# A change to a kernel

A Trainium2 kernel in raw Bass. Each change is traced through the code before it is run; then its result is given, and at the end why.

## The inputs

The reference program's inputs, by name, type and shape:

~~~text
x: float32 [8, 512, 256]
ctx_512: float32 [8, 1024, 128]
L0_attn_conv_w: float32 [256, 1, 3, 3]
L0_attn_pe_w: float32 [256, 256]
L0_attn_qkv_w: float32 [768, 256]
L0_attn_out_w: float32 [256, 256]
L0_xattn_Wk: float32 [256, 256]
L0_xattn_bk: float32 [256]
L0_xattn_Wq: float32 [256, 256]
L0_xattn_bq: float32 [256]
L0_xattn_Wv: float32 [256, 256]
L0_xattn_bv: float32 [256]
L0_xattn_Wck: float32 [128, 256]
L0_xattn_bck: float32 [256]
L0_xattn_Wcq: float32 [256, 256]
L0_xattn_bcq: float32 [256]
L0_xattn_Wcv: float32 [128, 256]
L0_xattn_bcv: float32 [256]
L0_xattn_Wp: float32 [256, 256]
L0_xattn_bp: float32 [256]
L0_ffn_signatures_raw: float32 [64, 256]
L0_ffn_knot_values: float32 [8]
L0_ffn_temperature: float32 [1]
L0_ffn_compress_w1: float32 [256, 64]
L0_ffn_compress_b1: float32 [64]
L0_ffn_compress_w2: float32 [64, 2]
L0_ffn_compress_b2: float32 [2]
L0_ffn_spline_w1: float32 [64, 2, 16]
L0_ffn_spline_b1: float32 [64, 16]
L0_ffn_spline_w2: float32 [64, 16, 1]
L0_ffn_spline_b2: float32 [64, 1]
L0_ffn_directions: float32 [64, 256]
L0_ffn_norm_gamma: float32 [256]
L0_ffn_norm_beta: float32 [256]
L0_ffn_output_scale: float32 [1]
~~~

## The kernel

This version passes the check below. Parts that the changes do not touch are left out, as marked.

~~~python
import concourse.bass as bass
from concourse import mybir
from contextlib import ExitStack
class Steps:
    def __init__(self, sem, per_batch, b):
        self.sem, self.per_batch, self.b, self.n = sem, per_batch, b, 0
    def mark(self, instruction):
        instruction.then_inc(self.sem, 1)
        self.n += 1
    def wait(self, engine):
        engine.wait_ge(self.sem, self.b * self.per_batch + self.n)
    def end(self):
        assert self.n == self.per_batch, (self.n, self.per_batch)
def decoder_layer(nc, x, xT, ctxT, conv_w, peT, qkvT, outT, Wk, bk, Wq, bq, Wv, bv, Wck, bck, Wcq, bcq,
                  Wcv, bcv, Wp, bp, signatures, knots, temperature, cw1, cb1, cw2, cb2, sw1, sb1, sw2, sb2,
                  directions, gamma, beta, output_scale, out):
    fp32 = mybir.dt.float32
    bf16 = mybir.dt.bfloat16
    ALU = mybir.AluOpType
    ACT = mybir.ActivationFunctionType
    AX = mybir.AxisListType
    B, S, D = x.shape
    CC, SC = ctxT.shape[1:]
    H, HD, P = 16, 16, 128
    KD = D // P
    NT = S // P
    NC = SC // P
    RH = S // H
    TILES = signatures.shape[0]
    CL, TPC = 8, TILES // 8
    NK = knots.shape[0]
    HID = cw1.shape[1]
    G = sw1.shape[2]
    SCALE = 1.0 / HD ** 0.5
    SHIFT = 6 * HD
    ROWS = SHIFT + 3
    QPART = (0, 0, 0, 1, 1, 2)
    KPART = (0, 1, 2, 0, 1, 0)
    MASKED = -1.0e30
    EPS = 1e-5
    ST = CL + TILES
    T_W1 = D
    T_B1 = T_W1 + 2 * G
    T_W2 = T_B1 + G
    T_B2 = T_W2 + G
    TABLE = T_B2 + 1
    SELF, CROSS = 0, 1
    GROUP = 32
    ROUNDS = [[(CROSS, 0, 0), (CROSS, 1, 1), (CROSS, 2, 2), (SELF, 0, 3)],
              [(CROSS, 3, 0), (CROSS, 4, 1), (CROSS, 5, 2), (SELF, 1, 3)],
              [(CROSS, 6, 0), (CROSS, 7, 1), (SELF, 2, 3), (SELF, 3, 3)]]
    GROUP_TILES = [[(k, t) for r in ROUNDS for k, t, g in r if g == group] for group in range(4)]
    UNITS = 10
    FIRST = 1
    PV_FIRST = 5
    DVE_STEPS = 104
    SIG_STEPS = 20
    POOL_STEPS = 4
    ctx = ExitStack()
    with ctx:
        def sb(name, shape, dt=fp32):
            return ctx.enter_context(nc.sbuf_tensor(name, shape, dt))
        def sem(name):
            return ctx.enter_context(nc.semaphore(name))
# ... lines 65 to 102 left out
        q_self, k_self = sb("q_self", [P, H, S], bf16), sb("k_self", [P, H, S], bf16)
        q_cross, k_cross = sb("q_cross", [P, H, S], bf16), sb("k_cross", [P, H, SC], bf16)
# ... lines 105 to 110 left out
        work = sb("work", [P, 6144])
# ... lines 112 to 116 left out
        max_cross = sb("max_cross", [P, NT])
        max_rest = sb("max_rest", [P, 2, 2, NT])
        max_parts = sb("max_parts", [P, 2, NT, 3], bf16)
        rec = sb("rec", [P, NT, 2])
        stats, mv = sb("stats", [P, NT, 6]), sb("mv", [P, NT, 2])
        ln_var, ln_r = sb("ln_var", [P, NT]), sb("ln_r", [P, NT])
        s1 = work[:, 0:2048].bitcast(bf16).rearrange("p (a t n) -> p a t n", a=2, t=NT)
        e1 = work[:, 2048:4096].bitcast(bf16).rearrange("p (a t n) -> p a t n", a=2, t=NT)
        p1T = work[:, 4096:5120].bitcast(bf16).rearrange("p (t n) -> p t n", t=4)
        parts = work[:, 0:1536].bitcast(bf16).rearrange("p (a s n) -> p a s n", a=2, s=3)
        rest = work[:, 1536:2560].rearrange("p (a n) -> p a n", a=2)
        pT_self = [w.rearrange("p (t n) -> p t n", t=NT) for w in (work[:, 0:2048], shared[:])]
        pT_cross = work[:, 2048:6144].rearrange("p (t n) -> p t n", t=NC)
        N = NT * ST
        def piece(i, n, t=NT):
            return work[:, 512 * i:512 * i + n].rearrange("p (t n) -> p t n", t=t)
        gate_in, low, frac, knot_at, step_at, seg = (work[:, 512 * i:512 * i + N] for i in range(6))
        gates = piece(0, N)
        c_eq, c_pick, l_eq, l_pick, sel = (piece(6, 5 * NT * CL)[:, :, CL * i:CL * (i + 1)] for i in range(5))
        sel_all = piece(7, NT * TILES)
# ... lines 137 to 145 left out
        bank = ctx.enter_context(nc.psum_tensor("bank", [P, 8, 512], fp32))
        def bankb(i, n=1):
            return bank[:, i:i + n, :].rearrange("p a n -> p (a n)").bitcast(bf16)
        waited = {e: sem(f"waited_{n}") for n, e in (("pe", nc.tensor), ("dve", nc.vector), ("pool", nc.gpsimd), ("sp", nc.sync))}
        w_in, x_in, xn_in, ctx_in = sem("w_in"), sem("x_in"), sem("xn_in"), sem("ctx_in")
        const_ready, init_step = sem("const_ready"), sem("init_step")
# ... lines 152 to 156 left out
        s1_mm, s1_evac, s1_neg, e1_ready = sem("s1_mm"), sem("s1_evac"), sem("s1_neg"), sem("e1_ready")
        n1_step, p1_ready, p1_tr, p1_evac = sem("n1_step"), sem("p1_ready"), sem("p1_tr"), sem("p1_evac")
        o1_mm, o1_evac = sem("o1_mm"), sem("o1_evac")
        feat_tr, feat_evac = sem("feat_tr"), sem("feat_evac")
        out_mm, res_done = sem("out_mm"), sem("res_done")
        ln_stats, ln_rstd, ln_done = sem("ln_stats"), sem("ln_rstd"), sem("ln_done")
        pj_mm, pj_hi, pj_rest, pj_mid, pj_parts = (sem(n) for n in ("pj_mm", "pj_hi", "pj_rest", "pj_mid", "pj_parts"))
        stack_in = [sem("stack_in_self"), sem("stack_in_cross")]
        qk1_out = [sem(f"qk1_out{i}") for i in range(4)]
        parts_out = [sem("parts_out0"), sem("parts_out1")]
        vj_mm, vj_evac = sem("vj_mm"), sem("vj_evac")
        s_mm, max_done = sem("s_mm"), sem("max_done")
        cross_max, q1_ready = sem("cross_max"), sem("q1_ready")
        parts_ready = [sem("parts_self"), sem("parts_cross")]
        max_tr = [sem("max_tr_self"), sem("max_tr_cross")]
        max_rows, m_step = sem("max_rows"), sem("m_step")
        sT_mm, pT_ready = sem("sT_mm"), sem("pT_ready")
        pv_mm, pv_evac, v_ready, v_pad, o_mm = (sem(n) for n in ("pv_mm", "pv_evac", "v_ready", "v_pad", "o_mm"))
        y_step, y_done = sem("y_step"), sem("y_done")
        route_mm, gelu_in, gelu_done, comp_mm = sem("route_mm"), sem("gelu_in"), sem("gelu_done"), sem("comp_mm")
# ... lines 177 to 179 left out
        def own_wait(engine):
            engine.sem_inc(waited[engine], 1)
        def wide(w):
            return w.rearrange("(k p) n -> p k n", p=P)
# ... lines 184 to 188 left out
                   (bp_row[:], bp.partition_broadcast(P)), (gamma_row[:], gamma.partition_broadcast(P)),
                   (beta_row[:], beta.partition_broadcast(P)), (sig_raw[:], signatures),
                   (knot_row[:], knots.partition_broadcast(P)), (temp[:, 0:1], temperature.partition_broadcast(P)),
                   (scale_col[:], output_scale.partition_broadcast(P)), (cw1_sb[:], wide(cw1)),
                   (cb1_col[:], cb1.rearrange("(p o) -> p o", o=1)), (cw2_sb[:], cw2),
                   (cb2_row[:], cb2.partition_broadcast(P)), (table[:, 0:D], directions),
                   (table[:, T_W1:T_B1], sw1.rearrange("t i g -> t (i g)")), (table[:, T_B1:T_W2], sb1),
                   (table[:, T_W2:T_B2], sw2.rearrange("t g o -> t (g o)")), (table[:, T_B2:TABLE], sb2)]
        W_IN = 16 * len(weights)
        unit_list = [(q_self, 0, 0, QPART), (q_self, 1, 0, QPART), (k_self, 0, 0, KPART), (k_self, 1, 0, KPART),
                     (q_cross, 0, 0, QPART), (q_cross, 1, 0, QPART), (k_cross, 0, 0, KPART), (k_cross, 1, 0, KPART),
                     (k_cross, 0, S, KPART), (k_cross, 1, S, KPART)]
        unit_bias = [bq_col, bq_col, bk_col, bk_col, bcq_col, bcq_col, bck_col, bck_col, bck_col, bck_col]
        STACK_IN = (16 * 6 * 4, 16 * 6 * (UNITS - 4))
        qk_dram = nc.dram_tensor("qk_dram", (2 * KD, P, S), bf16, kind="Internal").ap()
        parts_dram = nc.dram_tensor("parts_dram", (UNITS, 3, P, S), bf16, kind="Internal").ap()
        block = ctx.enter_context(nc.Block())
        @block.sync
        def _(sp):
            for primed in (qk1_in, out_dma):
                sp.sem_inc(primed, FIRST)
            for dst, src in weights:
                sp.dma_start(dst, src).then_inc(w_in, 16)
            with sp.Fori(0, B) as b:
                sp.wait_ge(conv_done, FIRST + b * KD)
                sp.wait_ge(const_ready, 1)
                for k in range(KD):
                    sp.dma_start(xT_pad[:, k, 1:S + 1], xT[b, k * P:(k + 1) * P, :]).then_inc(x_in, 16)
                sp.wait_ge(vj_mm, FIRST + b * (NT + NC))
                own_wait(nc.sync)
                sp.wait_ge(pj_mm, FIRST + b * UNITS)
                own_wait(nc.sync)
                sp.dma_start(ctx_sb[:], ctxT[b]).then_inc(ctx_in, 16)
                sp.wait_ge(ln_done, FIRST + b * 4)
                sp.dma_start(x_res[:], x[b].rearrange("(t p) d -> p t d", p=P)).then_inc(xn_in, 16)
                sp.wait_ge(sT_mm, FIRST + b * H * 8)
                own_wait(nc.sync)
                sp.wait_ge(s_mm, FIRST + b * H * 12)
                own_wait(nc.sync)
                for i in range(2 * KD):
                    sp.wait_ge(qk_evac, b * 2 * KD + i + 1)
                    sp.dma_start(qk_dram[i], qk_nat[:, i, :]).then_inc(qk1_out[i], 16)
                for i in range(2 * KD):
                    sp.wait_ge(qk1_out[i], b * 16 + 16)
                    dst = (q1_chunks if i < KD else k1T)[0:HD, 8 * (i % KD):8 * (i % KD) + 8, :]
                    sp.dma_start(dst, qk_dram[i].rearrange("(c j) s -> j c s", j=HD)).then_inc(qk1_in, 16)
                sp.wait_ge(s1_mm, (b + 1) * H * NT)
                own_wait(nc.sync)
                for u in range(UNITS + 1):
                    if u < UNITS:
                        sp.wait_ge(pj_parts, b * UNITS + u + 1)
                        sp.dma_start(parts_dram[u].rearrange("s p n -> p s n"), parts[:, u % 2]).then_inc(parts_out[u % 2], 16)
                    if u > 0:
                        stack, m, c0, which = unit_list[u - 1]
                        sp.wait_ge(parts_out[(u - 1) % 2], (b * (UNITS // 2) + (u - 1) // 2 + 1) * 16)
                        for r, part in enumerate(which):
                            dst = stack[HD * r:HD * (r + 1), 8 * m:8 * m + 8, c0:c0 + S]
                            src = parts_dram[u - 1, part].rearrange("(h j) s -> j h s", j=HD)
                            sp.dma_start(dst, src).then_inc(stack_in[SELF if u <= 4 else CROSS], 16)
                sp.wait_ge(ln_done, FIRST + 4 * (b + 1))
                sp.dma_start(out[b].rearrange("(t p) d -> p t d", p=P), y_sb[:]).then_inc(out_dma, 16)
            sp.wait_ge(out_dma, FIRST + 16 * B)
        @block.gpsimd
        def _(pool):
            for primed in (parts_ready[SELF], parts_ready[CROSS]):
                pool.sem_inc(primed, FIRST)
            n = [0]
            def init(ins):
                ins.then_inc(init_step, 1)
                n[0] += 1
                pool.wait_ge(init_step, n[0])
# ... lines 260 to 284 left out
            init(nc.gpsimd.memset(k_cross[SHIFT:P, :, :], -1.0))
            nc.gpsimd.memset(work[:, 0:1], 0.0).then_inc(const_ready, 1)
            with pool.Fori(0, B) as b:
                def rstd(k):
                    pool.wait_ge(ln_stats, b * 16 + 4 * k + 4)
                    own_wait(nc.gpsimd)
                    nc.gpsimd.tensor_scalar(ln_var[:], mv[:, :, 1], EPS, None, ALU.add).then_inc(pool_step, 1)
                    pool.wait_ge(pool_step, b * POOL_STEPS + k + 1)
                    nc.gpsimd.tensor_tensor(ln_r[:], ln_var[:], minus_half[:], ALU.pow).then_inc(ln_rstd, 1)
                pool.wait_ge(v_evac, b * 2 + 2)
                own_wait(nc.gpsimd)
                for q in range(4):
                    for a in range(4):
                        src = v_nat[RH * q:RH * (q + 1), :, :].rearrange("p g (t a j) -> p g t a j", t=4, a=4)[:, :, :, a, :]
                        dst = v1[RH * a:RH * (a + 1), :, :, :].rearrange("p (g q) t j -> p g q t j", q=4)[:, :, q]
                        nc.gpsimd.tensor_copy(dst, src).then_inc(v1_ready, 1)
                pool.wait_ge(qk1_in, FIRST + (b + 1) * 16 * 2 * KD)
                own_wait(nc.gpsimd)
# ... lines 303 to 305 left out
                rstd(0)
                pool.wait_ge(pj_mm, FIRST + (b + 1) * UNITS)
                own_wait(nc.gpsimd)
                pool.wait_ge(vj_mm, FIRST + (b + 1) * (NT + NC))
                own_wait(nc.gpsimd)
                for p in range(2):
                    nc.gpsimd.memset(v_head[p][:, :, HD + 1:], 0.0).then_inc(v_pad, 1)
                pool.wait_ge(vj_evac, (b + 1) * (NT + NC))
                own_wait(nc.gpsimd)
                with pool.Fori(0, H // 2) as i:
                    for p in range(2):
                        h = i * 2 + p
                        u = b * H + h
                        for kind in (SELF, CROSS):
# ... lines 320 to 327 left out
                            part = max_parts[:, kind, :, :]
                            nc.gpsimd.tensor_copy(part[:, :, 0], top_row[:]).then_inc(m_step, 1)
                            pool.wait_ge(m_step, step + 1)
                            nc.gpsimd.tensor_tensor(max_rest[:, kind, 0, :], top_row[:], part[:, :, 0], ALU.subtract).then_inc(m_step, 1)
                            pool.wait_ge(m_step, step + 2)
                            own_wait(nc.gpsimd)
                            nc.gpsimd.tensor_copy(part[:, :, 1], max_rest[:, kind, 0, :]).then_inc(m_step, 1)
                            pool.wait_ge(m_step, step + 3)
                            nc.gpsimd.tensor_tensor(part[:, :, 2], max_rest[:, kind, 0, :], part[:, :, 1], ALU.subtract).then_inc(parts_ready[kind], 1)
                        pool.wait_ge(pv_mm, PV_FIRST + 4 * u - 4)
                        own_wait(nc.gpsimd)
                        nc.gpsimd.tensor_copy(v_head[p][:, :, 0:HD + 1], v_all[:, :, h, :]).then_inc(v_ready, 1)
                for k in range(1, 4):
                    rstd(k)
        @block.scalar
        def _(act):
            for primed in (p1_evac,):
                act.sem_inc(primed, FIRST)
            act.wait_ge(w_in, W_IN)
            act.wait_ge(const_ready, 1)
            with act.Fori(0, B) as b:
                for i in range(2 * KD):
                    act.wait_ge(qk_mm, b * 2 * KD + i + 1)
                    if i == 0:
                        act.wait_ge(qk1_in, FIRST + b * 16 * 2 * KD)
                    nc.scalar.copy(qk_nat[:, i, :], bank[:, 2 + i, :]).then_inc(qk_evac, 1)
                def exp1(h, p):
                    u = b * H + h
                    act.wait_ge(s1_neg, u + 1)
                    if not (isinstance(h, int) and h == 0):
                        act.wait_ge(p1_ready, FIRST + 4 * u - 4)
                    for t in range(NT):
                        nc.scalar.activation(e1[:, p, t, :], s1[:, p, t, :], ACT.Exp, bias=neg1[:, p, t:t + 1],
                                             scale=SCALE, accum_out=den1[:, p, t:t + 1]).then_inc(e1_ready, 1)
                def evac1(h):
                    u = b * H + h
                    act.wait_ge(p1_tr, FIRST + u + 1)
                    act.wait_ge(o1_mm, FIRST + u)
                    for i in range(2):
                        nc.scalar.copy(p1T[:, 2 * i:2 * i + 2, :].rearrange("p a n -> p (a n)"), bankb(4 + i)).then_inc(p1_evac, 1)
                exp1(0, 0)
                with act.Fori(0, H // 2 - 1) as i:
# ... lines 370 to 372 left out
                        evac1(h - 1)
                exp1(H - 1, 1)
                evac1(H - 2)
                evac1(H - 1)
                def features(k, dst, src):
                    act.wait_ge(feat_tr, b * 4 + k + 1)
                    nc.scalar.copy(dst[:].rearrange("p k n -> p (k n)"), src).then_inc(feat_evac, 1)
                features(0, featA, bankb(7))
                features(1, featB, bank[:, 2:4, :].rearrange("p a n -> p (a n)"))
                for u in range(UNITS):
                    _, m, _, _ = unit_list[u]
                    act.wait_ge(pj_mm, FIRST + b * UNITS + u + 1)
                    if u < 2:
                        act.wait_ge(pv_mm, PV_FIRST + b * 4 * H)
                    else:
                        act.wait_ge(parts_out[u % 2], (b * (UNITS // 2) + u // 2) * 16)
                    nc.scalar.activation(parts[:, u % 2, 0, :], bank[:, 4 + u % 4, :], ACT.Identity,
                                         bias=unit_bias[u][:, m:m + 1], scale=1.0).then_inc(pj_hi, 1)
                    act.wait_ge(pj_rest, b * UNITS + u + 1)
                    nc.scalar.copy(parts[:, u % 2, 1, :], rest[:, u % 2, :]).then_inc(pj_mid, 1)
                def probabilities(kind, h, p):
                    n = b * H + h
                    for u in range(4):
                        act.wait_ge(sT_mm, FIRST + n * 8 + 4 * kind + u + 1)
                        c = 2 + 2 * (u % 2)
                        if kind == SELF:
                            nc.scalar.activation(pT_self[p][:, u, P * u:S], bank[:, c, 0:S - P * u], ACT.Exp,
                                                 scale=SCALE).then_inc(pT_ready, 1)
                        else:
                            nc.scalar.activation(pT_cross[:, 2 * u:2 * u + 2, :], bank[:, c:c + 2, :], ACT.Exp,
                                                 scale=SCALE).then_inc(pT_ready, 1)
                def groups(h):
                    act.wait_ge(pv_mm, PV_FIRST + (b * H + h) * 4 + 4)
                    nc.scalar.copy(o_groups, bank[:, 6, :]).then_inc(pv_evac, 1)
                def head(h, p):
                    probabilities(SELF, h, p)
                    groups(h - 1)
                    probabilities(CROSS, h, p)
# ... lines 411 to 418 left out
                features(3, featB, bank[:, 4:6, :].rearrange("p a n -> p (a n)"))
                act.wait_ge(route_mm, b + 1)
                nc.scalar.activation(gate_in.rearrange("p (t n) -> p t n", t=NT), bank[:, 6, 0:N].rearrange("p (t n) -> p t n", t=NT),
                                     ACT.Exp, scale=temp[:, 2:3]).then_inc(gate_exp, 1)
                act.wait_ge(gelu_in, b + 1)
                nc.scalar.activation(hT, bank[0:HID, 7, :], ACT.Gelu, bias=cb1_col[:, 0:1], scale=1.0).then_inc(gelu_done, 1)
                act.wait_ge(comp_b, b + 1)
                nc.scalar.activation(comp, comp_in, ACT.Tanh).then_inc(comp_done, 1)
                act.wait_ge(expert_tr, b + 1)
                nc.scalar.copy(expertT, bank[0:TILES, 5, :]).then_inc(expert_evac, 1)
        @block.vector
        def _(dve):
# ... lines 431 to 436 left out
            def link(ins):
                ins.then_inc(sig_ready, 1)
                setup[0] += 1
                dve.wait_ge(sig_ready, setup[0])
# ... lines 441 to 445 left out
            SIG_NAT = setup[0]
# ... lines 447 to 460 left out
            with dve.Fori(0, B) as b:
                st = Steps(dve_step, DVE_STEPS, b)
                def do(ins):
                    st.mark(ins)
                    st.wait(dve)
                def layernorm(k, src, dst):
                    for t in range(NT):
                        st.mark(nc.vector.bn_stats(stats[:, t, :], src[:, t, :]))
                    st.wait(dve)
                    own_wait(nc.vector)
                    for t in range(NT):
                        nc.vector.bn_aggr(mv[:, t, :], stats[:, t, :]).then_inc(ln_stats, 1)
                    dve.wait_ge(ln_stats, b * 16 + 4 * k + 4)
                    dve.wait_ge(ln_rstd, b * 4 + k + 1)
                    for t in range(NT):
                        ins = nc.vector.tensor_scalar(dst[:, t, :], src[:, t, :], mv[:, t, 0:1], ln_r[:, t:t + 1],
                                                      ALU.subtract, ALU.mult)
                        if t < NT - 1:
                            st.mark(ins)
                        else:
                            ins.then_inc(ln_done, 1)
                    st.wait(dve)
                    dve.wait_ge(ln_done, FIRST + b * 4 + k + 1)
                dve.wait_ge(x_in, b * 16 * KD + 16 * KD)
                for k in range(KD):
# ... lines 486 to 488 left out
                    nc.vector.scalar_tensor_tensor(featA[:, k, :], xT_pad[:, k, 2:S + 2], conv_sb[:, k, 2:3],
                                                   featA[:, k, :], ALU.mult, ALU.add).then_inc(conv_done, 1)
                dve.wait_ge(conv_done, FIRST + b * KD + KD)
                for k in range(KD):
                    dve.wait_ge(pe_mm, b * KD + k + 1)
                    nc.vector.tensor_tensor(featB[:, k, :], bank[:, k, :], featA[:, k, :], ALU.add).then_inc(xs_ready, 1)
                for i in range(2):
                    dve.wait_ge(v_mm, b * 2 + i + 1)
                    nc.vector.tensor_copy(v_nat[:, 2 * i:2 * i + 2, :].rearrange("p a n -> p (a n)"), bank[:, 6 + i, :]).then_inc(v_evac, 1)
                def scores1(h, p):
                    u = b * H + h
                    if not (isinstance(h, int) and h == 0):
                        dve.wait_ge(p1_tr, FIRST + u - 1)
                    for t in range(NT):
                        dve.wait_ge(s1_mm, u * 4 + t + 1)
                        nc.vector.tensor_scalar(s1[:, p, t, :], bank[:, t, :], 1.0, None, ALU.mult, ALU.max,
                                                accum_out=max1[:, p, t:t + 1]).then_inc(s1_evac, 1)
                    dve.wait_ge(s1_evac, u * 4 + 4)
                    nc.vector.tensor_scalar(neg1[:, p, :], max1[:, p, :], -SCALE, None, ALU.mult).then_inc(s1_neg, 1)
                def norm1(h, p):
                    u = b * H + h
                    dve.wait_ge(e1_ready, u * 4 + 4)
                    nc.vector.tensor_copy(denb1[:, p, :], den1[:, p, :]).then_inc(n1_step, 1)
                    dve.wait_ge(n1_step, u * 2 + 1)
                    nc.vector.reciprocal(rden1[:, p, :], denb1[:, p, :]).then_inc(n1_step, 1)
                    dve.wait_ge(n1_step, u * 2 + 2)
                    for t in range(NT):
                        nc.vector.tensor_scalar(s1[:, p, t, :], e1[:, p, t, :], rden1[:, p, t:t + 1], None,
                                                ALU.mult).then_inc(p1_ready, 1)
                def out1(h):
                    u = b * H + h
                    dve.wait_ge(o1_mm, FIRST + u + 1)
                    nc.vector.tensor_copy(o_nat[:, :, bass.ts(h, HD)],
                                          bank[:, 6, 0:NT * HD].rearrange("p (t j) -> p t j", t=NT)).then_inc(o1_evac, 1)
                scores1(0, 0)
                scores1(1, 1)
# ... lines 525 to 533 left out
                out1(H - 1)
                dve.wait_ge(xn_in, b * 16 + 16)
                for i in range(2):
                    dve.wait_ge(out_mm, b * 4 + i + 1)
                    nc.vector.tensor_tensor(x_res[:, 2 * i:2 * i + 2, :].rearrange("p a n -> p (a n)"),
                                            x_res[:, 2 * i:2 * i + 2, :].rearrange("p a n -> p (a n)"), bank[:, i, :],
                                            ALU.add).then_inc(res_done, 1)
                dve.wait_ge(res_done, b * 2 + 2)
                layernorm(0, x_res, x_res)
                def unit(u):
                    _, m, _, _ = unit_list[u]
                    dve.wait_ge(pj_hi, b * UNITS + u + 1)
                    nc.vector.scalar_tensor_tensor(rest[:, u % 2, :], bank[:, 4 + u % 4, :], unit_bias[u][:, m:m + 1],
                                                   parts[:, u % 2, 0, :], ALU.add, ALU.subtract).then_inc(pj_rest, 1)
                    dve.wait_ge(pj_mid, b * UNITS + u + 1)
                    nc.vector.tensor_tensor(parts[:, u % 2, 2, :], rest[:, u % 2, :], parts[:, u % 2, 1, :],
                                            ALU.subtract).then_inc(pj_parts, 1)
                def values(i):
                    dve.wait_ge(vj_mm, FIRST + b * (NT + NC) + i + 1)
                    row = bv_row if i < NT else bcv_row
                    nc.vector.tensor_tensor(v_all[:, i, :, 0:HD], bank[:, i % 4, 0:D].rearrange("p (h j) -> p h j", h=H),
                                            row[:].rearrange("p (h j) -> p h j", h=H), ALU.add).then_inc(vj_evac, 1)
                for u in range(4):
                    unit(u)
                for i in range(NT):
                    values(i)
                for u in range(4, UNITS):
                    unit(u)
                for i in range(NT, NT + NC):
                    values(i)
                def maxima(kind, h, j):
                    n = b * H + h
                    idx = n * 12 + 4 * kind + j
                    if j == 0:
                        dve.wait_ge(parts_ready[kind], FIRST + n)
                    dve.wait_ge(s_mm, FIRST + idx + 1)
                    if kind == SELF:
                        nc.vector.tensor_reduce(max_self[:, j:j + 1], bank[:, j % 2, 0:P * (j + 1)], AX.X, ALU.max).then_inc(max_done, 1)
                    else:
                        nc.vector.tensor_reduce(max_half[:, j // 2, j % 2:j % 2 + 1], bank[:, j % 2, :], AX.X, ALU.max).then_inc(max_done, 1)
                        if j == 7:
                            dve.wait_ge(max_done, idx + 1)
                            nc.vector.tensor_tensor(max_cross[:], max_half[:, :, 0], max_half[:, :, 1], ALU.max).then_inc(cross_max, 1)
                def put_rows(kind, h):
                    dve.wait_ge(max_tr[kind], FIRST + b * H + h + 1)
                    stack = q_self if kind == SELF else q_cross
                    nc.vector.tensor_copy(stack[SHIFT:ROWS, h, :], bankb(7)[0:3, S * kind:S * (kind + 1)]).then_inc(max_rows, 1)
                def finish(h):
                    n = b * H + h
                    dve.wait_ge(o_mm, n + 1)
                    o = bank[:, 6, 0:NT * 2 * (HD + 1)].rearrange("p (t k j) -> p t k j", t=NT, k=2)
                    nc.vector.reciprocal(rec[:], o[:, :, :, HD]).then_inc(y_step, 1)
                    dve.wait_ge(y_step, n * 2 + 1)
                    nc.vector.tensor_tensor(y_tmp[:], o[:, :, :, 0:HD], rec[:].unsqueeze(3).broadcast_to([P, NT, 2, HD]),
                                            ALU.mult).then_inc(y_done, 1)
                    dve.wait_ge(y_done, FIRST + n + 1)
                    nc.vector.tensor_tensor(y_sb[:, :, bass.ts(h, HD)], y_tmp[:, :, 0, :], y_tmp[:, :, 1, :],
                                            ALU.add).then_inc(y_step, 1)
                def head(h, first=False, last=False):
                    if not last:
# ... lines 594 to 617 left out
                def over_tiles(row):
                    return row[:].unsqueeze(1).broadcast_to([P, NT, D])
# ... lines 620 to 641 left out
                do(nc.vector.tensor_tensor(gate_in, frac, knot_at, ALU.add))
                def first_max(values, eq, pick):
                    do(nc.vector.tensor_reduce(top, values, AX.X, ALU.max))
                    do(nc.vector.tensor_tensor(eq, values, top.unsqueeze(2).broadcast_to([P, NT, CL]), ALU.is_equal))
                    do(nc.vector.tensor_tensor(eq, eq, first_weight[:].unsqueeze(1).broadcast_to([P, NT, CL]), ALU.mult))
                    do(nc.vector.tensor_reduce(best, eq, AX.X, ALU.max))
                    do(nc.vector.tensor_tensor(pick, eq, best.unsqueeze(2).broadcast_to([P, NT, CL]), ALU.is_equal))
# ... lines 649 to 662 left out
                nc.vector.tensor_tensor(comp_in, bank[:, 4, 0:2 * NT].rearrange("p (t i) -> p t i", t=NT),
                                        cb2_row[:].unsqueeze(1).broadcast_to([P, NT, 2]), ALU.add).then_inc(comp_b, 1)
                dve.wait_ge(comp_done, b + 1)
                dve.wait_ge(gather_mm, b + 1)
                def column(i):
                    return comp[:, :, i:i + 1].broadcast_to([P, NT, G])
# ... lines 669 to 688 left out
        def _(pe):
# ... lines 690 to 701 left out
            with pe.Fori(0, B) as b:
                def project(dst, lhsT, rhs, tiles=KD):
                    for k in range(tiles):
                        last = mm(dst, lhsT(k), rhs(k), start=(k == 0), stop=(k == tiles - 1))
                    return last
# ... lines 707 to 717 left out
                def scores1(h, static):
                    u = b * H + h
                    for t in range(NT):
                        if not static:
                            pe.wait_ge(s1_evac, u * 4 + (t - 3))
                        mm(bank[:, t, :], q1T[:, bass.ds(h * S + P * t, P)],
                           k1T[:, :, bass.ts(h, RH)], start=True, stop=True).then_inc(s1_mm, 1)
                def transpose1(h, p):
                    u = b * H + h
                    pe.wait_ge(p1_evac, FIRST + u * 2)
                    for t in range(NT):
                        pe.wait_ge(p1_ready, FIRST + u * 4 + t + 1)
                        for j in range(4):
                            last = nc.tensor.transpose(bankb(4, 2)[:, S * j + P * t:S * j + P * (t + 1)],
                                                       s1[:, p, t, P * j:P * (j + 1)], identb[:])
                    last.then_inc(p1_tr, 1)
                def pv1(h):
                    u = b * H + h
                    pe.wait_ge(p1_evac, FIRST + u * 2 + 2)
                    pe.wait_ge(o1_evac, FIRST + u)
                    for t in range(NT):
                        for j in range(4):
                            last = mm(bank[:, 6, HD * t:HD * (t + 1)], p1T[:, j, P * t:P * (t + 1)], v1[:, h, j, :],
                                      start=(j == 0), stop=(j == 3))
                    last.then_inc(o1_mm, 1)
# ... lines 743 to 765 left out
                def token_out(w):
                    for t in range(NT):
                        last = project(bank[:, t // 2, D * (t % 2):D * (t % 2 + 1)], lambda k: featA[:, k, P * t:P * (t + 1)],
                                       lambda k: w[:, k, :])
                        if t % 2:
                            last.then_inc(out_mm, 1)
                def to_features(src, first_bank):
                    for t in range(NT):
                        for k in range(KD):
                            last = nc.tensor.transpose(bank[:, first_bank + k, P * t:P * (t + 1)], src[:, t, P * k:P * (k + 1)], ident[:])
                    last.then_inc(feat_tr, 1)
                token_out(out_sb)
                pe.wait_ge(ln_done, FIRST + b * 4 + 1)
                to_features(x_res, 2)
                pe.wait_ge(feat_evac, b * 4 + 2)
                pe.wait_ge(ctx_in, b * 16 + 16)
                def unit(u):
                    stack, m, c0, _ = unit_list[u]
                    if u >= 4:
                        pe.wait_ge(pj_rest, b * UNITS + u - 3)
                    dst = bank[:, 4 + u % 4, :]
                    if u < 6:
                        w = (wq_sb, wk_sb, wcq_sb)[u // 2]
                        project(dst, lambda k: w[:, k, P * m:P * (m + 1)], lambda k: featB[:, k, :]).then_inc(pj_mm, 1)
                    else:
                        mm(dst, wck_sb[:, P * m:P * (m + 1)], ctx_sb[:, c0:c0 + S], start=True, stop=True).then_inc(pj_mm, 1)
                def values(i):
                    if i >= 4:
                        pe.wait_ge(vj_evac, b * (NT + NC) + i - 3)
                    if i < NT:
                        project(bank[:, i % 4, 0:D], lambda k: featB[:, k, P * i:P * (i + 1)], lambda k: wv_sb[:, k, :]).then_inc(vj_mm, 1)
                    else:
                        mm(bank[:, i % 4, 0:D], ctx_sb[:, P * (i - NT):P * (i - NT + 1)], wcv_sb[:], start=True, stop=True).then_inc(vj_mm, 1)
                for u in range(4):
                    unit(u)
                for i in range(NT):
                    values(i)
                for u in range(4, UNITS):
                    unit(u)
                for i in range(NT, NT + NC):
                    values(i)
                def scores(kind, h, j, static=False):
                    idx = (b * H + h) * 12 + 4 * kind + j
                    if not (static and idx_free(kind, j)):
                        pe.wait_ge(max_done, idx - 1)
                    if kind == SELF:
                        n = P * (j + 1)
                        mm(bank[:, j % 2, 0:n], q_self[0:SHIFT, h, P * j:n], k_self[0:SHIFT, h, 0:n], start=True, stop=False)
                        mm(bank[:, j % 2, P * j:n], identb[:], mask_q[:], start=False, stop=True).then_inc(s_mm, 1)
                    else:
                        mm(bank[:, j % 2, :], q_cross[0:SHIFT, h, P * (j // 2):P * (j // 2 + 1)],
                           k_cross[0:SHIFT, h, S * (j % 2):S * (j % 2 + 1)], start=True, stop=True).then_inc(s_mm, 1)
                def idx_free(kind, j):
                    return kind == SELF and j < 2
                def max_transpose(kind, h):
                    n = b * H + h
                    pe.wait_ge(parts_ready[kind], FIRST + n + 1)
                    pe.wait_ge(max_rows, FIRST + n * 2 + kind)
                    for t in range(NT):
                        last = nc.tensor.transpose(bankb(7)[0:3, S * kind + P * t:S * kind + P * (t + 1)],
                                                   max_parts[:, kind, t, :], identb[:])
                    last.then_inc(max_tr[kind], 1)
                def scoresT(kind, h, u, static=False):
                    n = b * H + h
                    if u == 0:
                        pe.wait_ge(max_rows, FIRST + n * 2 + kind + 1)
                    if not (static and kind == SELF and u < 2):
                        pe.wait_ge(pT_ready, n * 8 + 4 * kind + u - 1)
                    c = 2 + 2 * (u % 2)
                    if kind == SELF:
                        w = S - P * u
                        mm(bank[:, c, 0:w], k_self[0:ROWS, h, P * u:P * (u + 1)], q_self[0:ROWS, h, P * u:S], start=True, stop=False)
                        mm(bank[:, c, 0:P], identb[:], mask_k[:], start=False, stop=True).then_inc(sT_mm, 1)
                    else:
                        for i in range(2):
                            t = 2 * u + i
                            last = mm(bank[:, c + i, :], k_cross[0:ROWS, h, P * t:P * (t + 1)], q_cross[0:ROWS, h, :], start=True, stop=True)
                        last.then_inc(sT_mm, 1)
                def pv(h, p, r):
                    n = b * H + h
                    pe.wait_ge(pT_ready, n * 8 + 4 + 2 + r)
                    if r == 0:
                        pe.wait_ge(v_ready, n + 1)
                        pe.wait_ge(y_done, FIRST + n)
                    for kind, t, g in ROUNDS[r]:
                        tiles = GROUP_TILES[g]
                        q0 = P * t if kind == SELF else 0
                        pT = pT_self[p] if kind == SELF else pT_cross
                        ins = mm(bank[GROUP * g:GROUP * (g + 1), 6, q0:S], v_head[p][:, t if kind == SELF else NT + t, :],
                                 pT[:, t, q0:S], start=((kind, t) == tiles[0]), stop=((kind, t) == tiles[-1]),
                                 tile_position=(0, GROUP * g))
                        if (kind, t) == tiles[-1]:
                            ins.then_inc(pv_mm, 1)
                def sum_groups(h):
                    pe.wait_ge(pv_evac, b * H + h + 1)
                    w = 2 * (HD + 1)
                    for t in range(NT):
                        last = mm(bank[:, 6, w * t:w * (t + 1)], o_groups[:, P * t:P * (t + 1)], gather_groups[:],
                                  start=True, stop=True)
                    last.then_inc(o_mm, 1)
                def head(h, p, first=False, last=False):
                    def next_scores(kind, *tiles):
                        if not last:
                            for j in tiles:
                                scores(kind, h + 1, j)
                    def outputs(r):
                        if not first:
                            pv(h - 1, 1 - p, r)
# ... lines 874 to 892 left out
                    next_scores(CROSS, 4)
                    if not first:
                        sum_groups(h - 1)
                    next_scores(CROSS, 5)
                    scoresT(CROSS, h, 2)
                    next_scores(CROSS, 6)
                    scoresT(CROSS, h, 3)
                    next_scores(CROSS, 7)
                pe.wait_ge(stack_in[SELF], (b + 1) * STACK_IN[SELF])
                pe.wait_ge(vj_evac, (b + 1) * (NT + NC))
                pe.wait_ge(v_pad, (b + 1) * 2)
                for j in range(4):
                    scores(SELF, 0, j, static=True)
                pe.wait_ge(stack_in[CROSS], (b + 1) * STACK_IN[CROSS])
                for j in range(8):
                    scores(CROSS, 0, j)
                max_transpose(SELF, 0)
                head(0, 0, first=True)
                with pe.Fori(0, H // 2 - 1) as i:
                    for p in range(2):
# ... lines 913 to 941 left out
_OUT = ((8, 512, 256), "float32")
def kernel(**inputs):
# ... lines 944 to 948 left out
    def attn(n):
        return given["L0_attn_" + n]
    arrays = {"x": given["x"], "xT": given["x"].transpose(0, 2, 1), "ctxT": given["ctx_512"].transpose(0, 2, 1),
              "conv_w": attn("conv_w")[:, 0, :, 1], "peT": attn("pe_w").T, "qkvT": attn("qkv_w").T, "outT": attn("out_w").T}
    for n in ("Wk", "bk", "Wq", "bq", "Wv", "bv", "Wck", "bck", "Wcq", "bcq", "Wcv", "bcv", "Wp", "bp"):
        arrays[n] = given["L0_xattn_" + n]
    for n in ("signatures_raw", "knot_values", "temperature", "compress_w1", "compress_b1", "compress_w2", "compress_b2",
              "spline_w1", "spline_b1", "spline_w2", "spline_b2", "directions", "norm_gamma", "norm_beta", "output_scale"):
        arrays[n] = given["L0_ffn_" + n]
    for n in ("bq", "bk", "bcq", "bck"):
        arrays[n] = arrays[n].reshape(2, 128).T
    arrays = {n: np.ascontiguousarray(a) for n, a in arrays.items()}
    args = [nc.dram_tensor(n, a.shape, mybir.dt.from_np(a.dtype), kind="ExternalInput").ap() for n, a in arrays.items()]
    out = nc.dram_tensor("out", _OUT[0], mybir.dt.float32, kind="ExternalOutput").ap()
    decoder_layer(nc, *args, out)
    return run_bass_kernel_spmd(nc, [arrays], core_ids=[0]).results[0]["out"]
~~~

## The check

Each version is built for the chip and then run in the instruction-level simulator with its race detector on. The run must end, and the outputs must be finite and agree with the reference within bounds. A version can fail by a data race, a semaphore race, a deadlock, NaN or inf, wrong values, a read of memory that it has not written, or a refusal by the build. The simulator fills memory that was never written with NaN and refuses most reads of bytes that still belong to an earlier tile.

## Change 1, to the kernel above

~~~diff
--- before.py
+++ after.py
@@ -34,8 +34,7 @@
     SCALE = 1.0 / HD ** 0.5
     SHIFT = 6 * HD
     ROWS = SHIFT + 3
-    QPART = (0, 0, 0, 1, 1, 2)
-    KPART = (0, 1, 2, 0, 1, 0)
+    RUNS = [(0, 3, 0, 0), (3, 2, 1, 0), (5, 1, 2, 0)]
     MASKED = -1.0e30
     EPS = 1e-5
     ST = CL + TILES
@@ -51,6 +50,7 @@
               [(CROSS, 6, 0), (CROSS, 7, 1), (SELF, 2, 3), (SELF, 3, 3)]]
     GROUP_TILES = [[(k, t) for r in ROUNDS for k, t, g in r if g == group] for group in range(4)]
     UNITS = 10
+    PART_BUFS = 4
     FIRST = 1
     PV_FIRST = 5
     DVE_STEPS = 104
@@ -123,8 +123,8 @@
         s1 = work[:, 0:2048].bitcast(bf16).rearrange("p (a t n) -> p a t n", a=2, t=NT)
         e1 = work[:, 2048:4096].bitcast(bf16).rearrange("p (a t n) -> p a t n", a=2, t=NT)
         p1T = work[:, 4096:5120].bitcast(bf16).rearrange("p (t n) -> p t n", t=4)
-        parts = work[:, 0:1536].bitcast(bf16).rearrange("p (a s n) -> p a s n", a=2, s=3)
-        rest = work[:, 1536:2560].rearrange("p (a n) -> p a n", a=2)
+        parts = work[:, 0:3072].bitcast(bf16).rearrange("p (a s n) -> p a s n", a=PART_BUFS, s=3)
+        rest = work[:, 3072:4608].rearrange("p (a n) -> p a n", a=3)
         pT_self = [w.rearrange("p (t n) -> p t n", t=NT) for w in (work[:, 0:2048], shared[:])]
         pT_cross = work[:, 2048:6144].rearrange("p (t n) -> p t n", t=NC)
         N = NT * ST
@@ -163,7 +163,7 @@
         pj_mm, pj_hi, pj_rest, pj_mid, pj_parts = (sem(n) for n in ("pj_mm", "pj_hi", "pj_rest", "pj_mid", "pj_parts"))
         stack_in = [sem("stack_in_self"), sem("stack_in_cross")]
         qk1_out = [sem(f"qk1_out{i}") for i in range(4)]
-        parts_out = [sem("parts_out0"), sem("parts_out1")]
+        parts_out = [sem(f"parts_out{i}") for i in range(PART_BUFS)]
         vj_mm, vj_evac = sem("vj_mm"), sem("vj_evac")
         s_mm, max_done = sem("s_mm"), sem("max_done")
         cross_max, q1_ready = sem("cross_max"), sem("q1_ready")
@@ -195,11 +195,14 @@
                    (table[:, T_W1:T_B1], sw1.rearrange("t i g -> t (i g)")), (table[:, T_B1:T_W2], sb1),
                    (table[:, T_W2:T_B2], sw2.rearrange("t g o -> t (g o)")), (table[:, T_B2:TABLE], sb2)]
         W_IN = 16 * len(weights)
-        unit_list = [(q_self, 0, 0, QPART), (q_self, 1, 0, QPART), (k_self, 0, 0, KPART), (k_self, 1, 0, KPART),
-                     (q_cross, 0, 0, QPART), (q_cross, 1, 0, QPART), (k_cross, 0, 0, KPART), (k_cross, 1, 0, KPART),
-                     (k_cross, 0, S, KPART), (k_cross, 1, S, KPART)]
+        unit_list = [(q_self, 0, 0), (q_self, 1, 0), (k_self, 0, 0), (k_self, 1, 0),
+                     (q_cross, 0, 0), (q_cross, 1, 0), (k_cross, 0, 0), (k_cross, 1, 0), (k_cross, 0, S), (k_cross, 1, S)]
         unit_bias = [bq_col, bq_col, bk_col, bk_col, bcq_col, bcq_col, bck_col, bck_col, bck_col, bck_col]
-        STACK_IN = (16 * 6 * 4, 16 * 6 * (UNITS - 4))
+        STACK_IN = (16 * len(RUNS) * 4, 16 * len(RUNS) * (UNITS - 4))
+        HT = H // KD
+        def parts_stored(b, u):
+            per_batch = len(range(u % PART_BUFS, UNITS, PART_BUFS))
+            return (b * per_batch + u // PART_BUFS + 1) * 16
         qk_dram = nc.dram_tensor("qk_dram", (2 * KD, P, S), bf16, kind="Internal").ap()
         parts_dram = nc.dram_tensor("parts_dram", (UNITS, 3, P, S), bf16, kind="Internal").ap()
         block = ctx.enter_context(nc.Block())
@@ -237,13 +240,17 @@
                 for u in range(UNITS + 1):
                     if u < UNITS:
                         sp.wait_ge(pj_parts, b * UNITS + u + 1)
-                        sp.dma_start(parts_dram[u].rearrange("s p n -> p s n"), parts[:, u % 2]).then_inc(parts_out[u % 2], 16)
+                        sp.dma_start(parts_dram[u].rearrange("s p n -> p s n"), parts[:, u % PART_BUFS]).then_inc(parts_out[u % PART_BUFS], 16)
                     if u > 0:
-                        stack, m, c0, which = unit_list[u - 1]
-                        sp.wait_ge(parts_out[(u - 1) % 2], (b * (UNITS // 2) + (u - 1) // 2 + 1) * 16)
-                        for r, part in enumerate(which):
-                            dst = stack[HD * r:HD * (r + 1), 8 * m:8 * m + 8, c0:c0 + S]
-                            src = parts_dram[u - 1, part].rearrange("(h j) s -> j h s", j=HD)
+                        stack, m, c0 = unit_list[u - 1]
+                        sp.wait_ge(parts_out[(u - 1) % PART_BUFS], parts_stored(b, u - 1))
+                        for group, n, q_part, k_part in RUNS:
+                            dst = stack[HD * group:HD * (group + n), HT * m:HT * (m + 1), c0:c0 + S]
+                            if stack is q_self or stack is q_cross:
+                                dst = dst.rearrange("p h n -> p (h n)")
+                                src = parts_dram[u - 1, q_part].rearrange("(j h) n -> j (h n)", h=HT).unsqueeze(0).broadcast_to([n, HD, HT * S])
+                            else:
+                                src = parts_dram[u - 1, k_part:k_part + n].rearrange("s (j h) n -> (s j) h n", h=HT)
                             sp.dma_start(dst, src).then_inc(stack_in[SELF if u <= 4 else CROSS], 16)
                 sp.wait_ge(ln_done, FIRST + 4 * (b + 1))
                 sp.dma_start(out[b].rearrange("(t p) d -> p t d", p=P), y_sb[:]).then_inc(out_dma, 16)
@@ -379,17 +386,23 @@
                     nc.scalar.copy(dst[:].rearrange("p k n -> p (k n)"), src).then_inc(feat_evac, 1)
                 features(0, featA, bankb(7))
                 features(1, featB, bank[:, 2:4, :].rearrange("p a n -> p (a n)"))
-                for u in range(UNITS):
-                    _, m, _, _ = unit_list[u]
+                def high(u):
+                    m = unit_list[u][1]
                     act.wait_ge(pj_mm, FIRST + b * UNITS + u + 1)
-                    if u < 2:
+                    if u == 0:
                         act.wait_ge(pv_mm, PV_FIRST + b * 4 * H)
-                    else:
-                        act.wait_ge(parts_out[u % 2], (b * (UNITS // 2) + u // 2) * 16)
-                    nc.scalar.activation(parts[:, u % 2, 0, :], bank[:, 4 + u % 4, :], ACT.Identity,
+                    elif u >= PART_BUFS:
+                        act.wait_ge(parts_out[u % PART_BUFS], parts_stored(b, u - PART_BUFS))
+                    nc.scalar.activation(parts[:, u % PART_BUFS, 0, :], bank[:, 4 + u % 4, :], ACT.Identity,
                                          bias=unit_bias[u][:, m:m + 1], scale=1.0).then_inc(pj_hi, 1)
+                def middle(u):
                     act.wait_ge(pj_rest, b * UNITS + u + 1)
-                    nc.scalar.copy(parts[:, u % 2, 1, :], rest[:, u % 2, :]).then_inc(pj_mid, 1)
+                    nc.scalar.copy(parts[:, u % PART_BUFS, 1, :], rest[:, u % 3, :]).then_inc(pj_mid, 1)
+                high(0)
+                for u in range(1, UNITS):
+                    high(u)
+                    middle(u - 1)
+                middle(UNITS - 1)
                 def probabilities(kind, h, p):
                     n = b * H + h
                     for u in range(4):
@@ -540,26 +553,28 @@
                                             ALU.add).then_inc(res_done, 1)
                 dve.wait_ge(res_done, b * 2 + 2)
                 layernorm(0, x_res, x_res)
-                def unit(u):
-                    _, m, _, _ = unit_list[u]
+                def remainder(u):
+                    m = unit_list[u][1]
                     dve.wait_ge(pj_hi, b * UNITS + u + 1)
-                    nc.vector.scalar_tensor_tensor(rest[:, u % 2, :], bank[:, 4 + u % 4, :], unit_bias[u][:, m:m + 1],
-                                                   parts[:, u % 2, 0, :], ALU.add, ALU.subtract).then_inc(pj_rest, 1)
+                    if u >= 3:
+                        dve.wait_ge(pj_parts, b * UNITS + u - 2)
+                    nc.vector.scalar_tensor_tensor(rest[:, u % 3, :], bank[:, 4 + u % 4, :], unit_bias[u][:, m:m + 1],
+                                                   parts[:, u % PART_BUFS, 0, :], ALU.add, ALU.subtract).then_inc(pj_rest, 1)
+                def lowest(u):
                     dve.wait_ge(pj_mid, b * UNITS + u + 1)
-                    nc.vector.tensor_tensor(parts[:, u % 2, 2, :], rest[:, u % 2, :], parts[:, u % 2, 1, :],
+                    nc.vector.tensor_tensor(parts[:, u % PART_BUFS, 2, :], rest[:, u % 3, :], parts[:, u % PART_BUFS, 1, :],
                                             ALU.subtract).then_inc(pj_parts, 1)
                 def values(i):
                     dve.wait_ge(vj_mm, FIRST + b * (NT + NC) + i + 1)
                     row = bv_row if i < NT else bcv_row
                     nc.vector.tensor_tensor(v_all[:, i, :, 0:HD], bank[:, i % 4, 0:D].rearrange("p (h j) -> p h j", h=H),
                                             row[:].rearrange("p (h j) -> p h j", h=H), ALU.add).then_inc(vj_evac, 1)
-                for u in range(4):
-                    unit(u)
-                for i in range(NT):
-                    values(i)
-                for u in range(4, UNITS):
-                    unit(u)
-                for i in range(NT, NT + NC):
+                remainder(0)
+                for u in range(1, UNITS):
+                    remainder(u)
+                    lowest(u - 1)
+                lowest(UNITS - 1)
+                for i in range(NT + NC):
                     values(i)
                 def maxima(kind, h, j):
                     n = b * H + h
@@ -780,7 +795,7 @@
                 pe.wait_ge(feat_evac, b * 4 + 2)
                 pe.wait_ge(ctx_in, b * 16 + 16)
                 def unit(u):
-                    stack, m, c0, _ = unit_list[u]
+                    stack, m, c0 = unit_list[u]
                     if u >= 4:
                         pe.wait_ge(pj_rest, b * UNITS + u - 3)
                     dst = bank[:, 4 + u % 4, :]
@@ -796,13 +811,9 @@
                         project(bank[:, i % 4, 0:D], lambda k: featB[:, k, P * i:P * (i + 1)], lambda k: wv_sb[:, k, :]).then_inc(vj_mm, 1)
                     else:
                         mm(bank[:, i % 4, 0:D], ctx_sb[:, P * (i - NT):P * (i - NT + 1)], wcv_sb[:], start=True, stop=True).then_inc(vj_mm, 1)
-                for u in range(4):
+                for u in range(UNITS):
                     unit(u)
-                for i in range(NT):
-                    values(i)
-                for u in range(4, UNITS):
-                    unit(u)
-                for i in range(NT, NT + NC):
+                for i in range(NT + NC):
                     values(i)
                 def scores(kind, h, j, static=False):
                     idx = (b * H + h) * 12 + 4 * kind + j
@@ -846,6 +857,7 @@
                     pe.wait_ge(pT_ready, n * 8 + 4 + 2 + r)
                     if r == 0:
                         pe.wait_ge(v_ready, n + 1)
+                        pe.wait_ge(v_pad, b * 2 + 2)
                         pe.wait_ge(y_done, FIRST + n)
                     for kind, t, g in ROUNDS[r]:
                         tiles = GROUP_TILES[g]
@@ -899,8 +911,6 @@
                     scoresT(CROSS, h, 3)
                     next_scores(CROSS, 7)
                 pe.wait_ge(stack_in[SELF], (b + 1) * STACK_IN[SELF])
-                pe.wait_ge(vj_evac, (b + 1) * (NT + NC))
-                pe.wait_ge(v_pad, (b + 1) * 2)
                 for j in range(4):
                     scores(SELF, 0, j, static=True)
                 pe.wait_ge(stack_in[CROSS], (b + 1) * STACK_IN[CROSS])
@@ -955,8 +965,11 @@
     for n in ("signatures_raw", "knot_values", "temperature", "compress_w1", "compress_b1", "compress_w2", "compress_b2",
               "spline_w1", "spline_b1", "spline_w2", "spline_b2", "directions", "norm_gamma", "norm_beta", "output_scale"):
         arrays[n] = given["L0_ffn_" + n]
+    for n in ("Wq", "Wk", "Wcq", "Wck"):
+        w = arrays[n]
+        arrays[n] = w.reshape(w.shape[0], 2, 8, 16).transpose(0, 1, 3, 2).reshape(w.shape)
     for n in ("bq", "bk", "bcq", "bck"):
-        arrays[n] = arrays[n].reshape(2, 128).T
+        arrays[n] = arrays[n].reshape(2, 8, 16).transpose(2, 1, 0).reshape(128, 2)
     arrays = {n: np.ascontiguousarray(a) for n, a in arrays.items()}
     args = [nc.dram_tensor(n, a.shape, mybir.dt.from_np(a.dtype), kind="ExternalInput").ap() for n, a in arrays.items()]
     out = nc.dram_tensor("out", _OUT[0], mybir.dt.float32, kind="ExternalOutput").ap()
~~~

### Trace

1. Hunks in order.
 - `QPART`/`KPART` become `RUNS`; `PART_BUFS = 4` is added.
 - `parts` becomes 4 slots (work words 0:3072), and `rest` 3 slots (3072:4608).
 - `parts_out` becomes four semaphores.
 - `unit_list` loses a field; `STACK_IN`, `HT` and `parts_stored` change or are new.
 - SP: slot `u % 4`, three loads per unit instead of six.
 - ACT: `high`/`middle`, skewed by one unit.
 - DVE: `remainder`/`lowest`, skewed, then all 12 `values`.
 - PE: ten `unit`s, then twelve `values` on banks 0–3.
 - `pv` gains a `v_pad` wait.
 - The waits on `vj_evac` and `v_pad` before `scores(SELF, 0, j)` go.
 - Host: columns of Wq, Wk, Wcq, Wck and their biases are permuted.

2. Sizes. `parts` needs 4*3*512 bf16 = 6144 bf16 = 3072 words. `rest` needs 3*512 = 1536 words, ending at 4608, and `work` has 6144. Both views fit, with no new allocation.

3. Does the larger area hit live data? It now overlaps `e1` (2048:4096) and `p1T` (up to 5120). `e1` is read by `norm1`, whose `p1_ready` feeds PE's transposes. `p1T` is read by `pv1`, whose `o1_mm` DVE awaits in `out1(H - 1)`, ahead of any `remainder`. ACT's `high(0)` waits for `pj_mm`, which PE raises after all of that. Afterwards `pT_self` and `pT_cross` reuse the area, but `head(0, 0)` on PE comes after both `stack_in` totals, and each load was issued only after its store's `parts_out`. Closed.

4. Semaphore values. For u%4 = 0 and 1 there are three units per batch (0,4,8 and 1,5,9); for 2 and 3 there are two. `parts_stored(0, 0)` = 16, `(0, 4)` = 32, `(0, 8)` = 48, `(1, 0)` = 64; `(1, 2)` = (2+0+1)*16 = 48, following 32 in batch 0. Could two stores on one semaphore be in flight together? Store 4 is issued in iteration 4, and iteration 1 already waited for store 0. So each 16 belongs to one DMA, as the Trainium skill's DMA page requires for a wait to mean that the data has landed. `STACK_IN` = 16*3*4 = 192 and 16*3*6 = 288, matching three loads for units 0–3 and 4–9.

5. Pipeline, first trips. ACT: high 0, high 1, middle 0, high 2, middle 1. DVE: remainder 0, remainder 1, lowest 0, remainder 2, lowest 1. Remainder 1 needs `pj_hi` 2, which ACT raises before middle 0. Lowest 0 needs `pj_mid` 1, whose middle 0 needs `pj_rest` 1. No cycle there.
 Middle trip u = 5: `high(5)` waits for store 1, which SP issues at `pj_parts` 2, so after lowest 1. That needs middle 1, which precedes high 5 on ACT. `remainder(5)` waits for `pj_parts` 3, so lowest 2, which precedes it on DVE; it reuses `rest` slot 2, last read by middle 2 and lowest 2.
 Last: `middle(9)` and `lowest(9)` close the chains. PE's unit 9 waits for `pj_rest` 6, the remainder of unit 5, which last used bank 5. No deadlock.

6. New loads. `RUNS` gives Q groups 0–2 part 0, 3–4 part 1, 5 part 2; K groups parts 0,1,2, then 0,1, then 0. These are the old tuples. For K, "s (j h) n -> (s j) h n" merges because 16*8*512 = 65536 equals the step of s. For Q, the destination is [16n, 4096] and the source [n, 16, 4096] with a zero-stride repeat; counts agree and the order (copy, j) matches partition order. The destination keeps partitions in dim 0 alone as written. Whether the builder takes unequal ranks is not shown. The skill allows a source to repeat.

7. Host permutation. Column m*128 + h*16 + j moves to m*128 + j*8 + h, so a unit's partition is j*8 + h, as "(j h)" with h = 8 reads it. The bias array [m,h,j] transposed (2,1,0) gives row j*8+h, column m. Values agree.

8. PSUM banks at the units. Units use banks 4–7. Bank 7 held the features copied by `features(0, ...)`, and PE waits for `feat_evac` 2 before them. `values(0..3)` take banks 0–3: banks 0 and 1 were read by DVE before `layernorm(0, ...)`, whose `ln_done` PE awaits, and banks 2 and 3 fall under `feat_evac`. Closed.

9. End of `values`. PE's `values(i)` waits `vj_evac, ... i - 3`. In batch 0: i = 8 (bank 0) waits for 5, i = 9 (bank 1) for 6, i = 10 for 7, i = 11 (bank 3) for 8. So PE leaves the loop knowing only that evacuations 0–7 are done. Evacuations 8–11, which read banks 0–3 on DVE, may still be open.

10. What does PE do next? `pe.wait_ge(stack_in[SELF], ...)`, then `scores(SELF, 0, j, static=True)`. For j = 0, `if not (static and idx_free(kind, j))` is false, so no `max_done` wait. It writes `bank[:, 0, 0:128]` at once; j = 1 writes `bank[:, 1, 0:256]` likewise. Does `stack_in[SELF]` imply evacuations 8 and 9? Its 192 comes from loads of units 0–3, issued by SP after at most `pj_parts` 5, since iteration u = 4 waits for that first. `pj_parts` 5 is `lowest(4)`. On DVE, `lowest(4)` precedes `lowest(9)`, and every `values` comes later still. So that wait says nothing about `values(8)`.

11. Could another wait cover it? SP's only `vj_mm` wait stands at the batch start and concerns earlier batches. Pool's `vj_evac` wait guards `v_head` and reaches PE through `v_ready`, only in `pv`, after these scores. The new `pv` line adds `v_pad` alone. Lines between the `values` loop and the `stack_in` wait are definitions, `head` being partly left out but not called before. The removed `pe.wait_ge(vj_evac, (b + 1) * (NT + NC))` was the ordering edge.
 Thus DVE's `tensor_tensor` read of `bank[:, 0, 0:D]` in `values(8)` and PE's write in `scores(SELF, 0, 0)` are unordered; bank 1 has the same with `values(9)`. The skill's PSUM page says hardware neither arbitrates nor stalls when TensorE writes the bank and quadrant VectorE is reading.

12. Remaining places. Scores j = 2 and 3 wait for `max_done`, which DVE raises after all `values`, so those are ordered. Banks 2 and 3 are next written by `scoresT`, behind `max_rows`, also later on DVE. The moved `v_pad` precedes the first read of `v_head` in `pv`. Only banks 0 and 1 remain exposed.

13. Weighing. Sizes, counts, chains and permutation agree. The missing edge exists in every batch on every schedule, whether or not slow DMAs happen to hide the overlap in time. A detector working on ordering should report PE's write to bank 0 or 1 against DVE's value evacuation in the first batch. The rank difference of the Q load is a lesser, unproven risk of a build refusal. The forecast is a data race.

Verdict before the run: it fails with a data race (chance of passing: 6 in 100).

### Result

The version failed with a data race.

~~~text
PsumBankConflict: PSUM bank conflict (core 0): DVE READ(bank) and the earlier PE WRITE(bank) both use PSUM bank 0, partitions 0-31, and nothing orders them: the earlier instruction is PE instruction #656 and engine DVE is only synchronized with PE instructions through #651.
Prior Instruction I-2674 :  PE Matmult out=[dt.float32@bank_set:[[4096, 128], [1, 128]]] in=[dt.bfloat16@mask_q_set:[[128, 128], [1, 128]], dt.bfloat16@identb_set:[[128, 128], [1, 128]]] start_tensor_calc=False stop_tensor_calc=True tile_size=(128, 128) tile_position=(0, 0)  update:S[s_mm]++1
Current Instruction I-1438 : DVE TensorTensor wait:S[vj_mm]>=R[DVE_tmp_1435] out=[dt.float32@v_all_set+2176:[[3264, 128], [17, 16], [1, 16]]] in=[dt.float32@bank_set:[[4096, 128], [1, 256]], dt.float32@bcv_row_set:[[256, 128], [1, 256]]] op=AluOpType.add  update:S[vj_evac]++1
~~~

## Trying a fix

Steps 10 and 11 found it: PE #656 is the `mask_q` matmul of `scores(SELF, 0, 0)` in bank 0. DVE's read is `values(8)`, since 2176 = 8 * 16 * 17 in `v_all`, and it is ordered only after PE #651. PE must await the evacuations.

~~~diff
--- before.py
+++ after.py
@@ -912,4 +912,5 @@
                     next_scores(CROSS, 7)
                 pe.wait_ge(stack_in[SELF], (b + 1) * STACK_IN[SELF])
+                pe.wait_ge(vj_evac, (b + 1) * (NT + NC))
                 for j in range(4):
                     scores(SELF, 0, j, static=True)
~~~

The full `vj_evac` count puts the reads of `values(8)` and `values(9)` before PE's writes to banks 0 and 1. The count is 12 per batch, and DVE needs nothing from the later scores to reach it, so no cycle arises. The `v_pad` wait stays in `pv`. The permuted Q and K loads could still give wrong values, which the race hid, but their index arithmetic agrees with the host order; a pass is likely. Chance of passing: 90 in 100.

The patched version passed the check.

The run confirms that one PE wait on all 12 evacuations suffices for this check; the patched version was not run on a chip. It cures the fault, since the first two scores now write banks 0 and 1 only after DVE's `values(8)` and `values(9)` have read them. A count of `b * (NT + NC) + 10` would do in the same place: the full count also holds the first two scores behind evacuations 10 and 11. The rest of the change stays.

## Why change 1 failed

The rule is in the Trainium skill's PSUM page and in the check's message: TensorE's write and VectorE's read of one bank and quadrant must be ordered. Before the change, `pe.wait_ge(vj_evac, (b + 1) * (NT + NC))` at this place gave that order for the two scores that skip `max_done`.

A chip has the same missing edge: the page says hardware neither arbitrates nor stalls, and colliding reads mostly return wrong data; an early score write could also replace the values outright.

The trace in hindsight. The forecast of a data race was right; steps 9 to 11 decided it. The message names the bank 0 pair; bank 1 with `values(9)` follows from the same lines but is not named in it. One remark in step 11 is false, without effect on the verdict: Pool's `vj_evac` wait does not reach PE only through `v_ready` in `pv`. Pool raises `parts_ready` after that wait too, and PE awaits it in `max_transpose(SELF, 0)`, which still comes after these scores. Step 6 left open whether the builder takes unequal ranks in the Q load; the patched version keeps that load, so build and simulator accept it. It also keeps `v_pad` only in `pv`, as step 12 allowed.

To carry over. When a PE wait on an evacuation semaphore is removed, take the last value PE has awaited inside the producing loop, list the evacuations still open, and check whether the next PE writes to the same PSUM banks and quadrants have another wait that covers them.
